# A change to a kernel

A Trainium2 kernel in raw Bass. Each change is traced through the code before it is run; then its result is given, and at the end why.

## The inputs

The reference program's inputs, by name, type and shape:

~~~text
x: float32 [16, 56, 128]
ctx_768: float32 [16, 1500, 96]
L0_attn_W_qkv: float32 [128, 384]
L0_attn_b_qkv: float32 [384]
L0_attn_W_out: float32 [128, 128]
L0_attn_b_out: float32 [128]
L0_xattn_Wq: float32 [128, 1024]
L0_xattn_Wkv: float32 [96, 2048]
L0_xattn_Wproj: float32 [1024, 128]
L0_xattn_bproj: float32 [128]
L0_ffn_gate_w: float32 [8, 128]
L0_ffn_ln_gamma: float32 [128]
L0_ffn_ln_beta: float32 [128]
L0_ffn_fc1s: float32 [8, 512, 128]
L0_ffn_b1s: float32 [8, 512]
L0_ffn_fc2s: float32 [8, 128, 512]
L0_ffn_b2s: float32 [8, 128]
~~~

## The kernel

This version passes the check below. Parts that the changes do not touch are left out, as marked.

~~~python
from contextlib import ExitStack
import concourse.bass as bass
from concourse import mybir
F32 = mybir.dt.float32
F16 = mybir.dt.float16
I32 = mybir.dt.int32
ALU = mybir.AluOpType
ACT = mybir.ActivationFunctionType
X = mybir.AxisListType.X
P = 128
EPS = 1e-5
def decoder_layer(nc, x, ctx_768, W_qkv, b_qkv, W_out, b_out, Wq, Wkv, Wproj, bproj,
                  gate_w, ln_gamma, ln_beta, fc1s, b1s, fc2s, b2s, out):
    B, N, C = x.shape
    L, E = ctx_768.shape[1:]
    H = 16
    DH = C // H
    DK = Wq.shape[1] // H
    T = B * N
    ROWS = H * N
    TILES = ROWS // P
    KP = 125
    KC = L // KP
    GROUPS = 3
    GB = KC // GROUPS
    GW = GB * KP
    NE, F = fc1s.shape[:2]
    FC = F // P
    CAP = T // NE
    TT = T // CAP
    REP = P // NE
    ROUNDS = 7
    SCALE = float(DK) ** -0.5
    ATT = float(C) ** -0.5
    HALF = T // 2
    ctx = ExitStack()
    with ctx:
        def sb(name, shape, dt=F32):
            return ctx.enter_context(nc.sbuf_tensor(name, shape, dt))
        def sem(name):
            return ctx.enter_context(nc.semaphore(name))
        bank = [ctx.enter_context(nc.psum_tensor(f"bank{i}", [P, 512], F32)) for i in range(8)]
        SC = bank[0:3]
        TP = bank[3:5]
        ACC = bank[5]
        MISC = bank[6:8]
        ident = sb("ident", [P, P])
# ... lines 48 to 68 left out
        U = sb("U", [E, H, C])
        first_space = ExitStack()
        def at_first(name, shape, dt=F32):
            return first_space.enter_context(nc.sbuf_tensor(name, shape, dt))
# ... lines 73 to 85 left out
        oT = oT_space.enter_context(nc.sbuf_tensor("oT", [E, B, ROWS], F32))
        early_space = ExitStack()
        def early(name, shape, dt=F32):
            return early_space.enter_context(nc.sbuf_tensor(name, shape, dt))
# ... lines 90 to 95 left out
        xT = early("xT", [C, N])
# ... lines 97 to 107 left out
        aoT = early("aoT", [C, N])
        x1Thi = early("x1Thi", [C, N], F16)
        x1Tlo = early("x1Tlo", [C, N], F16)
        qT = early("qT", [C, N])
        cf = [early(f"cf{i}", [KP, KC, E]) for i in range(2)]
        cs = [early(f"cs{i}", [P, 2, KC, P], F16) for i in range(2)]
        cT = [early(f"cT{i}", [P, 2, KC, P], F16) for i in range(2)]
        qhi = [early(f"qhi{i}", [E, ROWS], F16) for i in range(2)]
        qlo = [early(f"qlo{i}", [E, ROWS], F16) for i in range(2)]
        prob = [early(f"prob{i}", [P, L]) for i in range(2)]
# ... lines 118 to 131 left out
        G = sb("G", [CAP, TT, NE, CAP], F16)
# ... lines 133 to 162 left out
        GT = sb("GT", [CAP, NE, TT, CAP], F16)
# ... lines 164 to 178 left out
        ld_ctx = [sem("ld_ctx0"), sem("ld_ctx1")]
# ... lines 180 to 193 left out
        qT_ready, qblk_ready, arec_scaled, x1Thi_ready, x1Tlo_ready = (sem(n) for n in (
            "qT_ready", "qblk_ready", "arec_scaled", "x1Thi_ready", "x1Tlo_ready"))
        qhi_ready, qlo_ready, cs_ready = (sem(n) for n in ("qhi_ready", "qlo_ready", "cs_ready"))
        cT_ready = [sem("cT0_ready"), sem("cT1_ready")]
        pad_ready = sem("pad_ready")
        sc_full, mx_done, nmax_ready, exp_done = (sem(n) for n in ("sc_full", "mx_done", "nmax_ready", "exp_done"))
        tp_full, pThi_ready, pTlo_ready, pv_done = (sem(n) for n in ("tp_full", "pThi_ready", "pTlo_ready", "pv_done"))
        den_ready, rden_ready, on_ready, oT_full, oT_ready = (sem(n) for n in (
            "den_ready", "rden_ready", "on_ready", "oT_full", "oT_ready"))
        f_pe, f_dve, f_act, f_pool = (sem(n) for n in ("f_pe", "f_dve", "f_act", "f_pool"))
        def count(p, h, per, off):
            return p * (2 * per) + (h * per + off)
        def wait(eng, s, val):
            if isinstance(val, int) and val <= 0:
                return
            eng.wait_ge(s, val)
        USES = [["xT", "qkv", "S", "PT0", "PT1"], ["PV", "aoT", "y", "x1T", "q0", "q1"]]
        READ = {"xT": (xT_ready, 1, 1), "qkv": (qkv_ready, 1, 1), "S": (es_ready, 1, 1),
                "PT0": (aT_ready, 2, 1), "PT1": (aT_ready, 2, 2), "PV": (ao_ready, 1, 1),
                "aoT": (aoT_ready, 1, 1), "y": (x1_ready, 1, 1), "x1T": (x1Tlo_ready, 1, 1),
                "q0": (qlo_ready, 2, 1), "q1": (qlo_ready, 2, 2)}
        def stage(name):
            k = int(name in USES[1])
            return (k, USES[k].index(name)) if name in USES[k] else (None, None)
        def wait_full(eng, p, h, name):
            k, n = stage(name)
            eng.wait_ge(misc_full[k], count(p, h, len(USES[k]), n + 1))
        def wait_bank_read(eng, p, h, name):
            k, n = stage(name)
            s, per, off = READ[USES[k][n - 1]]
            wait(eng, s, count(p, h, per, off if n >= 1 else off - per))
        def batch(p, h):
            return p * 2 + h
        def tp_bank(h, t, k):
            return TP[(3 * (h * TILES + t) + k) % 2]
        def parts(h, t, k):
            i = (h * TILES + t) % len(pThi[k])
            return pThi[k][i], pTlo[k][i]
        M_BANK, U_BANK = [0, 1, 2, 3], [4, 5, 0, 1]
        CONSTS = 20
        LD_SMALL = 5 * 16
        LD_LATE = 5 * 16
        LD_FFN = 2 * 16
        AGGR3 = 4 + 2 * TT
        NORM3 = AGGR3 + TT
        GATE_T = NORM3 + 2
        AGGR4 = GATE_T + 2 * TT
        NORM4 = AGGR4 + TT
        VALS = NORM4 + 5
        FLAG = [VALS + 4 * r + 3 for r in range(ROUNDS)]
        MGE = VALS + 4 * ROUNDS + 1
        MGT = MGE + 1
        V2 = MGT + 4
        SEL = V2 + 3
        G0 = SEL + 8
        YG = G0 + TT + 1
        HB = [YG + 3] + [YG + 4 + 3 * e for e in range(NE - 1)]
        OLO = [YG + 6 + 3 * e for e in range(NE - 1)] + [YG + 5 + 3 * (NE - 1)]
        OUT_READY = [OLO[-1] + 1, OLO[-1] + 2]
        PE_BEFORE_SEARCH = 9
        SEARCH_GROUPS = [3, 3, 2, 2, 2, 2, 2]
        SEARCH = [PE_BEFORE_SEARCH + r + 1 + sum(SEARCH_GROUPS[:r]) for r in range(ROUNDS)]
        VN_FULL = PE_BEFORE_SEARCH + ROUNDS + 2 * NE + 1
        MASK_FULL = VN_FULL + 2
        TOT_FULL = MASK_FULL + 3
        G_FULL = TOT_FULL + 1
        f = G_FULL + TT
        HID = [f] + [f + 1 if e == 1 else f + 3 * (e - 1) for e in range(1, NE)]
        DOWN = [f + 2] + [f + 1 + 3 * e for e in range(1, NE - 1)] + [f + 3 * (NE - 1)]
        SCAT = [f + 5 + 3 * e for e in range(NE - 2)] + [f + 3 * (NE - 1) + 1, f + 3 * (NE - 1) + 2]
        WT0 = 4
        GT0 = WT0 + 2 * NE
        GELU0 = GT0 + TT + 1
        def pass_wait(eng):
            eng.sem_inc(passed, 1)
        blk = ctx.enter_context(nc.Block())
        @blk.sync
        def _(sp):
            sp.dma_start(xin[:, :, :], x.rearrange("b n c -> n b c")).then_inc(ld_x, 16)
            sp.dma_start(wq[:, :], Wq).then_inc(ld_wq, 16)
            sp.dma_start(wkv[:, :], Wkv).then_inc(ld_wkv, 16)
            sp.dma_start(wqkv[:, :], W_qkv).then_inc(ld_qkv, 16)
            sp.dma_start(cf[0][:, :, :], ctx_768[0].rearrange("(p c) e -> p c e", p=KP)).then_inc(ld_ctx[0], 16)
            sp.dma_start(cf[1][:, :, :], ctx_768[1].rearrange("(p c) e -> p c e", p=KP)).then_inc(ld_ctx[1], 16)
            sp.dma_start(wproj[:, :, :], Wproj.rearrange("(a p) c -> p a c", p=P)).then_inc(ld_wproj, 16)
            sp.wait_ge(mu_ready, 8)
            sp.dma_start(fc1[:, :, :], fc1s.rearrange("e (f p) c -> p (e f) c", p=P)).then_inc(ld_ffn, 16)
            sp.dma_start(fc2[:, :, :], fc2s.rearrange("e c f -> c e f")).then_inc(ld_ffn, 16)
            def turn_context(s, turn):
                sp.wait_ge(cs_ready, turn)
                pass_wait(sp)
                sp.dma_start_transpose(cT[s][:, :, :, :].rearrange("p a b k -> p (a b) k"),
                                       cs[s][:, :, :, :].rearrange("p a b k -> p (a b k)")).then_inc(cT_ready[s], 16)
            def load_context(s, b):
                sp.dma_start(cf[s][:, :, :], ctx_768[b].rearrange("(p c) e -> p c e", p=KP)).then_inc(ld_ctx[s], 16)
            with sp.Fori(1, B // 2) as p:
                for h in range(2):
                    turn_context(h, p * 4 + (2 * h - 2))
                    load_context(h, p * 2 + h)
            for h in range(2):
                turn_context(h, 2 * B - 2 + 2 * h)
            sp.wait_ge(oT_ready, B * TILES)
            for h in range(2):
                sp.dma_start(x1p[h * N:(h + 1) * N, :, :], x1[:, h::2, :]).then_inc(ld_late, 16)
            sp.dma_start(gam[:, :], ln_gamma.partition_broadcast(CAP)).then_inc(ld_late, 16)
            sp.dma_start(bet[:, :], ln_beta.partition_broadcast(CAP)).then_inc(ld_late, 16)
            sp.dma_start(b2r[:, :, :], b2s.unsqueeze(0)).then_inc(ld_late, 16)
            o = out.rearrange("b n c -> (b n) c").rearrange("(j t) c -> t j c", t=CAP)
            for g in range(2):
                sp.wait_ge(f_dve, OUT_READY[g])
                sp.dma_start(o[:, 4 * g:4 * g + 4, :], res[:, 4 * g:4 * g + 4, :]).then_inc(stored, 16)
            sp.wait_ge(stored, 32)
        @blk.gpsimd
        def _(pool):
            steps = [0]
            def made(ins):
                steps[0] += 1
                ins.then_inc(const_ready, 1)
            def follows():
                pool.wait_ge(const_ready, steps[0])
# ... lines 314 to 345 left out
            def rstd(p, h, k):
                pool.wait_ge(aggr_done[k], count(p, h, 1, 1))
                pass_wait(pool)
                pool.tensor_scalar(ve[k][:, :], mv[k][:, 1:2], EPS, None, ALU.add).then_inc(eps_done[k], 1)
                pool.wait_ge(eps_done[k], count(p, h, 1, 1))
                pool.tensor_tensor(rs[k][:, :], ve[k][:, :], neghalf[0:N, 0:1], ALU.pow).then_inc(rstd_done[k], 1)
            def bc(ap, shape, axis):
                return ap.unsqueeze(axis).to_broadcast(shape)
            def mask_q(p, h):
                pool.wait_ge(qT_ready, count(p, h, 1, 1))
                pool.tensor_tensor(qblk[:, :, :], bc(qT[:, :], [C, H, N], 1), bc(headmask[:, :], [C, H, N], 2),
                                   ALU.mult).then_inc(qblk_ready, 1)
            def soften(p, h):
                pool.wait_ge(arec_scaled, count(p, h, 1, 1))
                pool.tensor_tensor(en[:, :, :], ep[:, :, :], bc(arec[:, :], [P, TILES, N], 2),
                                   ALU.mult).then_inc(en_ready, 1)
            def split_high(p, h):
                pool.wait_ge(ld_ctx[h], (p + 1) * 16)
                wait(pool, pv_done, count(p, h, TILES, -TILES))
                pass_wait(pool)
                pool.tensor_copy(cs[h][0:KP, 0, :, 0:E], cf[h][:, :, :]).then_inc(cs_ready, 1)
            def split_low(p, h):
                pool.wait_ge(cs_ready, count(p, h, 2, 1))
                pool.tensor_tensor(cs[h][0:KP, 1, :, 0:E], cf[h][:, :, :], cs[h][0:KP, 0, :, 0:E],
                                   ALU.subtract).then_inc(cs_ready, 1)
            def half(p, h, last=False):
                np_, nh = (p, 1) if h == 0 else (p + 1, 0)
                if not last:
                    rstd(p + 1, h, 0)
                split_high(np_, nh)
                rstd(np_, nh, 1)
                if not last:
                    mask_q(p + 1, h)
                split_low(np_, nh)
                if not last:
                    soften(p + 1, h)
            pool.wait_ge(const_ready, CONSTS)
            rstd(0, 0, 0)
            mask_q(0, 0)
            rstd(0, 1, 0)
            pool.wait_ge(pad_ready, 2)
            split_high(0, 0)
            soften(0, 0)
            split_low(0, 0)
# ... lines 390 to 398 left out
            def f_rstd(n, after):
                pool.wait_ge(f_dve, after)
                pool.tensor_scalar(fve[:, :], fmv[:, :, 1], EPS, None, ALU.add).then_inc(f_pool, 1)
                pool.wait_ge(f_pool, n)
                pool.tensor_tensor(frs[:, :], fve[:, :], neghalf[0:CAP, :], ALU.pow).then_inc(f_pool, 1)
# ... lines 404 to 414 left out
            pool.wait_ge(f_pool, 7)
            pool.tensor_tensor(ylo[:, :, :], y1[:, :, :], yhi[:, :, :], ALU.subtract).then_inc(f_pool, 1)
        @blk.tensor
        def _(pe):
            def prep(name, p, h):
                m = MISC[stage(name)[0]]
                wait_bank_read(pe, p, h, name)
                if name == "xT":
                    pe.wait_ge(norm_done[0], count(p, h, 1, 1))
                    pass_wait(pe)
                    ins = pe.transpose(m[:, 0:N], xn[0][:, :], ident[0:N, 0:N])
                elif name == "qkv":
                    pe.wait_ge(xT_ready, count(p, h, 1, 1))
                    pe.matmul(m[:, 0:N], wqkv[:, 0:C], xT[:, :], start=True, stop=True)
                    pe.matmul(m[:, N:2 * N], wqkv[:, C:2 * C], xT[:, :], start=True, stop=True)
                    ins = pe.matmul(m[0:N, P:2 * P], xT[:, :], wqkv[:, 2 * C:3 * C], start=True, stop=True)
                elif name == "S":
                    pe.wait_ge(qkv_ready, count(p, h, 1, 1))
                    pe.wait_ge(qblk_ready, count(p, h, 1, 1))
                    q = qblk[:, :, :].rearrange("c h n -> c (h n)")
                    for t in range(TILES):
                        ins = pe.matmul(m[:, t * N:(t + 1) * N], q[:, t * P:(t + 1) * P], kT[:, :],
                                        start=True, stop=True)
                elif name in ("PT0", "PT1"):
                    pe.wait_ge(en_ready, count(p, h, 1, 1))
                    pass_wait(pe)
                    first = 0 if name == "PT0" else 4
                    for t in range(first, min(first + 4, TILES)):
                        ins = pe.transpose(m[0:N, (t - first) * P:(t - first + 1) * P], en[:, t, :], ident[:, :])
                elif name == "PV":
                    pe.wait_ge(aT_ready, count(p, h, 2, 2))
                    pass_wait(pe)
                    for k in range(H):
                        ins = pe.matmul(m[0:N, k * DH:(k + 1) * DH], aT[:, k * N:(k + 1) * N],
                                        v[:, k * DH:(k + 1) * DH], start=True, stop=True)
                elif name == "aoT":
                    pe.wait_ge(ao_ready, count(p, h, 1, 1))
                    pass_wait(pe)
                    ins = pe.transpose(m[:, 0:N], ao[:, :], ident[0:N, 0:N])
                elif name == "y":
                    pe.wait_ge(aoT_ready, count(p, h, 1, 1))
                    pe.matmul(m[0:N, 0:C], aoT[:, :], wout[:, :], start=True, stop=False)
                    ins = pe.matmul(m[0:N, 0:C], onesrow[:, 0:N], bout[:, :], start=False, stop=True)
                elif name == "x1T":
                    pe.wait_ge(norm_done[1], count(p, h, 1, 1))
                    pass_wait(pe)
                    ins = pe.transpose(m[:, 0:N], xn[1][:, :], ident[0:N, 0:N])
                else:
                    pe.wait_ge(x1Tlo_ready, count(p, h, 1, 1))
                    first = 0 if name == "q0" else H // 2
                    for k in range(H // 2):
                        o = m[0:E, k * N:(k + 1) * N]
                        pe.matmul(o, Mhi[:, first + k, :], x1Thi[:, :], start=True, stop=False)
                        pe.matmul(o, Mhi[:, first + k, :], x1Tlo[:, :], start=False, stop=False)
                        ins = pe.matmul(o, Mlo[:, first + k, :], x1Thi[:, :], start=False, stop=True)
                ins.then_inc(misc_full[stage(name)[0]], 1)
            def scores(p, h, t, k):
                if t == 0 and k == 0:
                    pe.wait_ge(qlo_ready, count(p, h, 2, 2))
                    pe.wait_ge(cT_ready[h], p * 16 + 16)
                wait(pe, exp_done, count(p, h, 3 * TILES, 3 * t + k - 2))
                rows = slice(t * P, (t + 1) * P)
                hi = cT[h][0:E, 0, GB * k:GB * k + GB, 0:KP]
                lo = cT[h][0:E, 1, GB * k:GB * k + GB, 0:KP]
                o = SC[k][:, 0:GW].rearrange("p (b k) -> p b k", k=KP)
                pe.matmul(o, qhi[h][:, rows], hi, start=True, stop=False)
                pe.matmul(o, qhi[h][:, rows], lo, start=False, stop=False)
                pe.matmul(o, qlo[h][:, rows], hi, start=False, stop=True).then_inc(sc_full, 1)
            def turn(p, h, t, k):
                pe.wait_ge(exp_done, count(p, h, 3 * TILES, 3 * t + k + 1))
                wait(pe, pTlo_ready, count(p, h, 3 * TILES, 3 * t + k - 1))
                src = prob[(h * TILES + t) % 2]
                for j in range(GB):
                    c = (GB * k + j) * KP
                    ins = pe.transpose(tp_bank(h, t, k)[0:KP, j * P:(j + 1) * P], src[:, c:c + KP], ident[:, :])
                ins.then_inc(tp_full, 1)
            def weigh(p, h, t, k):
                s = h if t >= 0 else 1 - h
                if k == 0:
                    wait(pe, oT_ready, count(p, h, TILES, t))
                pe.wait_ge(pTlo_ready, count(p, h, 3 * TILES, 3 * t + k + 1))
                o = ACC[:, 0:E]
                pt = parts(h, t, k)
                for j in range(GB):
                    hi, lo = cs[s][0:KP, 0, GB * k + j, 0:E], cs[s][0:KP, 1, GB * k + j, 0:E]
                    pe.matmul(o, pt[0][:, j, :], hi, start=(k == 0 and j == 0), stop=False)
                    pe.matmul(o, pt[0][:, j, :], lo, start=False, stop=False)
                    ins = pe.matmul(o, pt[1][:, j, :], hi, start=False, stop=(k == GROUPS - 1 and j == GB - 1))
                if k == GROUPS - 1:
                    ins.then_inc(pv_done, 1)
            def turn_out(p, h, t):
                pe.wait_ge(on_ready, count(p, h, TILES, t))
                pe.transpose(ACC[0:E, P:2 * P], on[:, :], ident[:, :]).then_inc(oT_full, 1)
            FIRST_STAGE = {(1, "a"): ["xT"], (1, "c"): ["qkv"], (3, "b"): ["S"], (5, "a"): ["PT0"], (5, "c"): ["PT1"]}
            SECOND_STAGE = {(0, "b"): ["aoT"], (1, "b"): ["y"], (2, "b"): ["x1T"], (3, "c"): ["q0"], (4, "c"): ["q1"]}
            FIRST_STAGE[6, "c"] = ["PV"]
            def half(p, h, first=False, last=False, more_first=True):
                np_, nh = (p, 1) if h == 0 else (p + 1, 0)
                def prepare(t, place):
                    for name in FIRST_STAGE.get((t, place), []) if more_first else []:
                        prep(name, p + 1, h)
                    for name in SECOND_STAGE.get((t, place), []) if not last else []:
                        prep(name, np_, nh)
                for t in range(TILES):
                    nxt = (p, h, t + 1) if t < TILES - 1 else (np_, nh, 0)
                    before = not (first and t == 0)
                    more = not (last and t == TILES - 1)
                    if more:
                        scores(*nxt, 0)
                    if before:
                        turn(p, h, t - 1, 2)
                    if more:
                        scores(*nxt, 1)
                    turn(p, h, t, 0)
                    if not (first and t < 2):
                        turn_out(p, h, t - 1)
                    prepare(t, "a")
                    if more:
                        scores(*nxt, 2)
                    turn(p, h, t, 1)
                    if before:
                        weigh(p, h, t - 1, 0)
                    prepare(t, "b")
                    if before:
                        weigh(p, h, t - 1, 1)
                        weigh(p, h, t - 1, 2)
                    prepare(t, "c")
            def turn_weight(g):
                for a in range(4):
                    if g < 2:
                        c = (4 * g + a) * P
                        ins = pe.transpose(bank[g][:, a * P:(a + 1) * P], wq[:, c:c + P], ident[:, :])
                    else:
                        c = (4 * (g - 2) + a) * P
                        ins = pe.transpose(bank[g][:, a * P:a * P + E], wkv[:, c:c + P], ident[0:E, 0:E])
                ins.then_inc(wT_full, 1)
            def make_m(g):
                if g == 0:
                    pe.wait_ge(wT_ready, 4)
                for k in range(4):
                    a, q = 4 * (g // 2) + k, g % 2
                    ins = pe.matmul(bank[M_BANK[g]][:, k * P:k * P + E], wqT[q * DK:(q + 1) * DK, a, :],
                                    wkT[q * DK:(q + 1) * DK, a, :], start=True, stop=True)
                ins.then_inc(mu_full, 1)
            def make_u(g):
                if g == 0:
                    pe.wait_ge(wT_ready, 6)
                    pe.wait_ge(ld_wproj, 16)
                if g >= 2:
                    pe.wait_ge(mu_ready, g - 1)
                    pe.wait_ge(mlo_ready, g - 1)
                for k in range(4):
                    a, q = 4 * (g // 2) + k, g % 2
                    ins = pe.matmul(bank[U_BANK[g]][0:E, k * P:(k + 1) * P], wvT[q * DK:(q + 1) * DK, a, :],
                                    wproj[q * DK:(q + 1) * DK, a, :], start=True, stop=True)
                ins.then_inc(mu_full, 1)
# ... lines 571 to 588 left out
            prep("PT1", 0, 0)
            make_u(0)
            prep("PV", 0, 0)
            prep("xT", 0, 1)
            make_u(1)
            prep("aoT", 0, 0)
            prep("qkv", 0, 1)
            pe.wait_ge(ld_small, LD_SMALL)
            prep("y", 0, 0)
            make_u(2)
            prep("S", 0, 1)
            prep("x1T", 0, 0)
            make_u(3)
            prep("PT0", 0, 1)
            pe.wait_ge(mlo_ready, 4)
            prep("q0", 0, 0)
            prep("PT1", 0, 1)
            prep("q1", 0, 0)
            prep("PV", 0, 1)
            pe.wait_ge(mu_ready, 8)
            for k in range(GROUPS):
                scores(0, 0, 0, k)
            half(0, 0, first=True)
# ... lines 612 to 622 left out
            def done(ins):
                ins.then_inc(f_pe, 1)
# ... lines 625 to 726 left out
            def down(e):
                pe.wait_ge(f_act, GELU0 + e)
                if e >= 1:
                    pe.wait_ge(f_dve, OLO[e - 1])
                o = bank[7][0:CAP, 0:C]
                for a in range(FC):
                    pe.matmul(o, hg[e % 2][:, a, :], fc2T[:, FC * e + a, :], start=(a == 0), stop=False)
                done(pe.matmul(o, onesrow[:, :], b2r[:, e, :], start=False, stop=True))
# ... lines 735 to 754 left out
        def _(act):
# ... lines 756 to 764 left out
            act.preload_act_table(ACT.Exp)
            def copy(o, i):
                return act.activation(o, i, ACT.Copy)
            def turn_weight(g):
                act.wait_ge(wT_full, g + 1)
                b = bank[g][:, :].rearrange("p (a k) -> p a k", k=P)
                if g < 2:
                    copy(wqT[:, 4 * g:4 * g + 4, :], b).then_inc(wT_ready, 1)
                else:
                    w = wkT if g < 4 else wvT
                    copy(w[:, 4 * (g % 2):4 * (g % 2) + 4, :], b[:, :, 0:E]).then_inc(wT_ready, 1)
            def heads(g):
                return slice(8 * (g // 2) + g % 2, 8 * (g // 2) + 8, 2)
            def make_m(g):
                act.wait_ge(mu_full, g + 1)
                act.activation(Mhi[:, heads(g), :], bank[M_BANK[g]][:, :].rearrange("p (a k) -> p a k", k=P)[:, :, 0:E],
                               ACT.Copy, scale=SCALE).then_inc(mu_ready, 1)
            def make_u(g):
                act.wait_ge(mu_full, g + 5)
                copy(U[:, heads(g), :], bank[U_BANK[g]][0:E, :].rearrange("p (a k) -> p a k", k=P)).then_inc(mu_ready, 1)
            def prep(name, p, h):
                if name == "exp":
                    act.wait_ge(es_ready, count(p, h, 1, 1))
                    act.activation(ep[:, :, :], es[:, :, :], ACT.Exp).then_inc(ep_ready, 1)
                    return
                m = MISC[stage(name)[0]]
                wait_full(act, p, h, name)
                if name == "xT":
                    copy(xT[:, :], m[:, 0:N]).then_inc(xT_ready, 1)
                elif name == "x1T":
                    copy(x1Thi[:, :], m[:, 0:N]).then_inc(x1Thi_ready, 1)
                elif name == "PT0":
                    copy(aT[:, 0:4 * P], m[0:N, :]).then_inc(aT_ready, 1)
                elif name == "PT1":
                    copy(aT[:, 4 * P:ROWS], m[0:N, 0:ROWS - 4 * P]).then_inc(aT_ready, 1)
                elif name == "PV":
                    copy(ao[:, :], m[0:N, 0:C]).then_inc(ao_ready, 1)
                elif name == "aoT":
                    copy(aoT[:, :], m[:, 0:N]).then_inc(aoT_ready, 1)
                else:
                    c = HALF * (name == "q1")
                    copy(qhi[h][:, c:c + HALF], m[0:E, 0:HALF]).then_inc(qhi_ready, 1)
            def expo(p, h, t):
                act.wait_ge(nmax_ready, count(p, h, TILES, t + 1))
                i = (h * TILES + t) % 2
                for k in range(GROUPS):
                    act.activation(prob[i][:, k * GW:(k + 1) * GW], SC[k][:, 0:GW], ACT.Exp, bias=nmax[:, 0:1],
                                   accum_out=sum3[i][:, k:k + 1]).then_inc(exp_done, 1)
            def take(p, h, t, k):
                act.wait_ge(tp_full, count(p, h, 3 * TILES, 3 * t + k + 1))
                copy(parts(h, t, k)[0][:, :, :].rearrange("p j k -> p (j k)"), tp_bank(h, t, k)[0:KP, :]).then_inc(pThi_ready, 1)
            def take_out(p, h, t, b):
                act.wait_ge(oT_full, count(p, h, TILES, t))
                copy(oT[:, b, ((t - 1) % TILES) * P:((t - 1) % TILES + 1) * P], ACC[0:E, P:2 * P]).then_inc(oT_ready, 1)
            FIRST_STAGE = {(1, "b"): ["xT"], (3, "c"): ["exp"], (5, "b"): ["PT0"], (6, "a"): ["PT1"]}
            SECOND_STAGE = {(0, "a"): ["PV"], (0, "c"): ["aoT"], (2, "c"): ["x1T"], (4, "a"): ["q0"], (5, "a"): ["q1"]}
            def half(p, h, first=False, last=False, more_first=True):
                np_, nh = (p, 1) if h == 0 else (p + 1, 0)
                def prepare(t, place):
                    for name in FIRST_STAGE.get((t, place), []) if more_first else []:
                        prep(name, p + 1, h)
                    for name in SECOND_STAGE.get((t, place), []) if not last else []:
                        prep(name, np_, nh)
                for t in range(TILES):
                    nxt = (p, h, t + 1) if t < TILES - 1 else (np_, nh, 0)
                    if not (first and t == 0):
                        take(p, h, t - 1, 2)
                    take(p, h, t, 0)
                    if not (first and t < 2):
                        take_out(p, h, t - 1, batch(p, h) - (t < 2))
                    prepare(t, "a")
                    take(p, h, t, 1)
                    prepare(t, "b")
                    if not (last and t == TILES - 1):
                        expo(*nxt)
                    prepare(t, "c")
# ... lines 841 to 851 left out
            prep("PT1", 0, 0)
            make_u(0)
            prep("PV", 0, 0)
            prep("xT", 0, 1)
            make_u(1)
            prep("aoT", 0, 0)
            make_u(2)
            prep("exp", 0, 1)
            prep("x1T", 0, 0)
            make_u(3)
            prep("PT0", 0, 1)
            prep("q0", 0, 0)
            prep("PT1", 0, 1)
            prep("q1", 0, 0)
            expo(0, 0, 0)
            half(0, 0, first=True)
            half(0, 1)
# ... lines 869 to 876 left out
            def done(ins):
                ins.then_inc(f_act, 1)
# ... lines 879 to 902 left out
        def _(dve):
            def bc(ap, shape, axis):
                return ap.unsqueeze(axis).to_broadcast(shape)
            def stats(src, p, h, k):
                wait(dve, norm_done[k], count(p, h, 1, 0))
                pass_wait(dve)
                dve.bn_stats(st[k][:, :], src).then_inc(stats_done[k], 1)
                dve.wait_ge(stats_done[k], count(p, h, 1, 1))
                wait(dve, rstd_done[k], count(p, h, 1, 0))
                pass_wait(dve)
                dve.bn_aggr(mv[k][:, :], st[k][:, :]).then_inc(aggr_done[k], 1)
            def norm(src, p, h, k):
                dve.wait_ge(rstd_done[k], count(p, h, 1, 1))
                dve.tensor_scalar(xn[k][:, :], src, mv[k][:, 0:1], rs[k][:, 0:1], ALU.subtract,
                                  ALU.mult).then_inc(norm_done[k], 1)
            def prep(name, p, h):
                b = batch(p, h)
                k, _ = stage(name)
                if k is not None:
                    m = MISC[k]
                    wait_full(dve, p, h, name)
                if name == "stats1":
                    stats(xin[:, b, :], p, h, 0)
                elif name == "norm1":
                    norm(xin[:, b, :], p, h, 0)
                elif name == "qkv":
                    dve.tensor_scalar(qT[:, :], m[:, 0:N], bq[:, 0:1], None, ALU.add).then_inc(qT_ready, 1)
                    dve.tensor_scalar(kT[:, :], m[:, N:2 * N], bk[:, 0:1], None, ALU.add)
                    dve.tensor_tensor(v[:, :], m[0:N, P:2 * P], bv[:, :], ALU.add).then_inc(qkv_ready, 1)
                elif name == "S":
                    s = m[:, 0:TILES * N].rearrange("p (t n) -> p t n", n=N)
                    dve.tensor_reduce(amax[:, :], s, X, ALU.max, negate=True).then_inc(amax_ready, 1)
                    dve.wait_ge(amax_ready, count(p, h, 1, 1))
                    dve.tensor_tensor(es[:, :, :], s, bc(amax[:, :], [P, TILES, N], 2), ALU.add).then_inc(es_ready, 1)
                elif name == "soft":
                    dve.wait_ge(ep_ready, count(p, h, 1, 1))
                    dve.tensor_reduce(asum[:, :], ep[:, :, :], X, ALU.add).then_inc(asum_ready, 1)
                    dve.wait_ge(asum_ready, count(p, h, 1, 1))
                    dve.reciprocal(arec[:, :], asum[:, :]).then_inc(arec_ready, 1)
                    dve.wait_ge(arec_ready, count(p, h, 1, 1))
                    dve.tensor_scalar(arec[:, :], arec[:, :], ATT, None, ALU.mult).then_inc(arec_scaled, 1)
                elif name == "y":
                    dve.tensor_tensor(x1[:, b, :], m[0:N, 0:C], xin[:, b, :], ALU.add).then_inc(x1_ready, 1)
                    dve.wait_ge(x1_ready, count(p, h, 1, 1))
                    stats(x1[:, b, :], p, h, 1)
                elif name == "norm2":
                    norm(x1[:, b, :], p, h, 1)
                elif name in ("q0", "q1"):
                    k = int(name == "q1")
                    dve.wait_ge(qhi_ready, count(p, h, 2, k + 1))
                    cols = slice(k * HALF, (k + 1) * HALF)
                    dve.tensor_tensor(qlo[h][:, cols], m[0:E, 0:HALF], qhi[h][:, cols],
                                      ALU.subtract).then_inc(qlo_ready, 1)
                elif name == "x1T":
                    dve.wait_ge(x1Thi_ready, count(p, h, 1, 1))
                    dve.tensor_tensor(x1Tlo[:, :], m[:, 0:N], x1Thi[:, :], ALU.subtract).then_inc(x1Tlo_ready, 1)
            def maximum(p, h, t, k):
                dve.wait_ge(sc_full, count(p, h, 3 * TILES, 3 * t + k + 1))
                if k == 0:
                    wait(dve, nmax_ready, count(p, h, TILES, t))
                dve.tensor_reduce(mx3[:, k:k + 1], SC[k][:, 0:GW], X, ALU.max).then_inc(mx_done, 1)
            def maxima(p, h, t):
                dve.wait_ge(mx_done, count(p, h, 3 * TILES, 3 * t + 3))
                wait(dve, exp_done, count(p, h, 3 * TILES, 3 * t))
                dve.tensor_reduce(nmax[:, :], mx3[:, :], X, ALU.max, negate=True).then_inc(nmax_ready, 1)
            def take(p, h, t, k):
                dve.wait_ge(pThi_ready, count(p, h, 3 * TILES, 3 * t + k + 1))
                hi, lo = parts(h, t, k)
                dve.tensor_tensor(lo[:, :, :].rearrange("p j k -> p (j k)"), tp_bank(h, t, k)[0:KP, :],
                                  hi[:, :, :].rearrange("p j k -> p (j k)"),
                                  ALU.subtract).then_inc(pTlo_ready, 1)
            def denominators(p, h, t):
                dve.wait_ge(exp_done, count(p, h, 3 * TILES, 3 * t))
                wait(dve, rden_ready, count(p, h, TILES, t - 1))
                dve.tensor_reduce(den[:, :], sum3[(h * TILES + t - 1) % 2][:, :], X, ALU.add).then_inc(den_ready, 1)
            def invert(p, h, t):
                dve.wait_ge(den_ready, count(p, h, TILES, t))
                wait(dve, on_ready, count(p, h, TILES, t - 1))
                dve.reciprocal(rden[:, :], den[:, :]).then_inc(rden_ready, 1)
            def normalise(p, h, t):
                dve.wait_ge(rden_ready, count(p, h, TILES, t))
                dve.wait_ge(pv_done, count(p, h, TILES, t))
                wait(dve, oT_full, count(p, h, TILES, t - 1))
                dve.tensor_scalar(on[:, :], ACC[:, 0:E], rden[:, 0:1], None,
                                  ALU.mult).then_inc(on_ready, 1)
            FIRST_STAGE = {(0, "a"): ["stats1"], (0, "c"): ["norm1"], (2, "a"): ["qkv"], (3, "c"): ["S"], (4, "a"): ["soft"]}
            SECOND_STAGE = {(1, "c"): ["y"], (2, "a"): ["norm2"], (3, "a"): ["x1T"], (4, "a"): ["q0"], (5, "a"): ["q1"]}
            def half(p, h, first=False, last=False, more_first=True):
                np_, nh = (p, 1) if h == 0 else (p + 1, 0)
                def prepare(t, place):
                    for name in FIRST_STAGE.get((t, place), []) if more_first else []:
                        prep(name, p + 1, h)
                    for name in SECOND_STAGE.get((t, place), []) if not last else []:
                        prep(name, np_, nh)
                for t in range(TILES):
                    nxt = (p, h, t + 1) if t < TILES - 1 else (np_, nh, 0)
                    before = not (first and t == 0)
                    more = not (last and t == TILES - 1)
                    if more:
                        maximum(*nxt, 0)
                    if not (first and t < 2):
                        normalise(p, h, t - 1)
                    if before:
                        denominators(p, h, t)
                    if before:
                        take(p, h, t - 1, 2)
                    if more:
                        maximum(*nxt, 1)
                    if before:
                        invert(p, h, t)
                    if more:
                        maximum(*nxt, 2)
                        maxima(*nxt)
                    prepare(t, "a")
                    take(p, h, t, 0)
                    prepare(t, "b")
                    take(p, h, t, 1)
                    prepare(t, "c")
            for i in range(2):
                dve.memset(cs[i][:, :, :, :].rearrange("p a b k -> p (a b k)").bitcast(mybir.dt.uint32),
                           0).then_inc(pad_ready, 1)
            dve.wait_ge(const_ready, CONSTS)
            dve.wait_ge(ld_x, 16)
            prep("stats1", 0, 0)
            prep("norm1", 0, 0)
            dve.wait_ge(ld_bias, 48)
            def make_m(g):
                dve.wait_ge(mu_ready, g + 1)
                heads = slice(8 * (g // 2) + g % 2, 8 * (g // 2) + 8, 2)
                dve.scalar_tensor_tensor(Mlo[:, heads, :],
                                         bank[M_BANK[g]][:, :].rearrange("p (a k) -> p a k", k=P)[:, :, 0:E],
                                         SCALE, Mhi[:, heads, :], ALU.mult, ALU.subtract).then_inc(mlo_ready, 1)
            prep("qkv", 0, 0)
            prep("stats1", 0, 1)
# ... lines 1037 to 1040 left out
            make_m(2)
            prep("soft", 0, 0)
            make_m(3)
            prep("qkv", 0, 1)
            prep("y", 0, 0)
            prep("S", 0, 1)
            prep("norm2", 0, 0)
            prep("x1T", 0, 0)
            prep("soft", 0, 1)
            prep("q0", 0, 0)
            prep("q1", 0, 0)
# ... lines 1052 to 1067 left out
            def done(ins, at=None):
                n[0] += 1
                ins.then_inc(f_dve, 1)
                assert at is None or at == n[0], (at, n[0])
            def settle():
                dve.wait_ge(f_dve, n[0])
# ... lines 1074 to 1082 left out
            def f_stats(src, at):
                settle()
                for j in range(TT):
                    done(dve.bn_stats(fst[:, j, :], src[:, j, :]))
                settle()
                for j in range(TT):
                    done(dve.bn_aggr(fmv[:, j, :], fst[:, j, :]), at if j == TT - 1 else None)
            def f_norm(dst, src, pool_steps, at):
                dve.wait_ge(f_pool, pool_steps)
                settle()
                for j in range(TT):
                    done(dve.tensor_scalar(dst[:, j, :], src[:, j, :], fmv[:, j, 0:1], frs[:, j:j + 1],
                                           ALU.subtract, ALU.mult), at if j == TT - 1 else None)
# ... lines 1096 to 1164 left out
            def add_b1(e):
                dve.wait_ge(f_pe, HID[e])
                if e >= 2:
                    dve.wait_ge(f_act, GELU0 + e - 2)
                done(dve.tensor_tensor(hb[e % 2][:, :, :], bank[5 + e % 2][:, 0:HALF].rearrange("p (f s) -> p f s", s=CAP),
                                       bc(b1T[:, e, :], [P, FC, CAP], 2), ALU.add), HB[e])
# ... lines 1171 to 1188 left out
_INS = ['x', 'ctx_768', 'L0_attn_W_qkv', 'L0_attn_b_qkv', 'L0_attn_W_out', 'L0_attn_b_out', 'L0_xattn_Wq',
        'L0_xattn_Wkv', 'L0_xattn_Wproj', 'L0_xattn_bproj', 'L0_ffn_gate_w', 'L0_ffn_ln_gamma', 'L0_ffn_ln_beta',
        'L0_ffn_fc1s', 'L0_ffn_b1s', 'L0_ffn_fc2s', 'L0_ffn_b2s']
def kernel(**inputs):
# ... lines 1193 to 1198 left out
    for name in _INS:
        a = _np.ascontiguousarray(inputs[name])
        arrays[f"in_{name}"] = a
        args.append(nc.dram_tensor(f"in_{name}", a.shape, _mybir.dt.from_np(a.dtype), kind="ExternalInput").ap())
    shape = arrays["in_x"].shape
    args.append(nc.dram_tensor("out_0", shape, _mybir.dt.float32, kind="ExternalOutput").ap())
# ... lines 1205 to 1208 left out
~~~

## The check

Each version is built for the chip and then run in the instruction-level simulator with its race detector on. The run must end, and the outputs must be finite and agree with the reference within bounds. A version can fail by a data race, a semaphore race, a deadlock, NaN or inf, wrong values, a read of memory that it has not written, or a refusal by the build. The simulator fills memory that was never written with NaN and refuses most reads of bytes that still belong to an earlier tile.

## Change 1, to the kernel above

~~~diff
--- before.py
+++ after.py
@@ -110,8 +110,8 @@
         x1Tlo = early("x1Tlo", [C, N], F16)
         qT = early("qT", [C, N])
         cf = [early(f"cf{i}", [KP, KC, E]) for i in range(2)]
-        cs = [early(f"cs{i}", [P, 2, KC, P], F16) for i in range(2)]
-        cT = [early(f"cT{i}", [P, 2, KC, P], F16) for i in range(2)]
+        cs = [early(f"cs{i}", [KP, 2, KC, E], F16) for i in range(2)]
+        cT = [early(f"cT{i}", [E, 2, L], F16) for i in range(2)]
         qhi = [early(f"qhi{i}", [E, ROWS], F16) for i in range(2)]
         qlo = [early(f"qlo{i}", [E, ROWS], F16) for i in range(2)]
         prob = [early(f"prob{i}", [P, L]) for i in range(2)]
@@ -194,8 +194,7 @@
         qT_ready, qblk_ready, arec_scaled, x1Thi_ready, x1Tlo_ready = (sem(n) for n in (
             "qT_ready", "qblk_ready", "arec_scaled", "x1Thi_ready", "x1Tlo_ready"))
         qhi_ready, qlo_ready, cs_ready = (sem(n) for n in ("qhi_ready", "qlo_ready", "cs_ready"))
-        cT_ready = [sem("cT0_ready"), sem("cT1_ready")]
-        pad_ready = sem("pad_ready")
+        cThi_ready, cTlo_ready = sem("cThi_ready"), sem("cTlo_ready")
         sc_full, mx_done, nmax_ready, exp_done = (sem(n) for n in ("sc_full", "mx_done", "nmax_ready", "exp_done"))
         tp_full, pThi_ready, pTlo_ready, pv_done = (sem(n) for n in ("tp_full", "pThi_ready", "pTlo_ready", "pv_done"))
         den_ready, rden_ready, on_ready, oT_full, oT_ready = (sem(n) for n in (
@@ -207,10 +206,11 @@
             if isinstance(val, int) and val <= 0:
                 return
             eng.wait_ge(s, val)
-        USES = [["xT", "qkv", "S", "PT0", "PT1"], ["PV", "aoT", "y", "x1T", "q0", "q1"]]
+        USES = [["xT", "qkv", "S", "PT0", "PT1", "c0", "c1"], ["PV", "aoT", "y", "x1T", "c2", "q0", "q1"]]
         READ = {"xT": (xT_ready, 1, 1), "qkv": (qkv_ready, 1, 1), "S": (es_ready, 1, 1),
                 "PT0": (aT_ready, 2, 1), "PT1": (aT_ready, 2, 2), "PV": (ao_ready, 1, 1),
                 "aoT": (aoT_ready, 1, 1), "y": (x1_ready, 1, 1), "x1T": (x1Tlo_ready, 1, 1),
+                "c0": (cTlo_ready, 3, 1), "c1": (cTlo_ready, 3, 2), "c2": (cTlo_ready, 3, 3),
                 "q0": (qlo_ready, 2, 1), "q1": (qlo_ready, 2, 2)}
         def stage(name):
             k = int(name in USES[1])
@@ -279,19 +279,13 @@
             sp.wait_ge(mu_ready, 8)
             sp.dma_start(fc1[:, :, :], fc1s.rearrange("e (f p) c -> p (e f) c", p=P)).then_inc(ld_ffn, 16)
             sp.dma_start(fc2[:, :, :], fc2s.rearrange("e c f -> c e f")).then_inc(ld_ffn, 16)
-            def turn_context(s, turn):
-                sp.wait_ge(cs_ready, turn)
-                pass_wait(sp)
-                sp.dma_start_transpose(cT[s][:, :, :, :].rearrange("p a b k -> p (a b) k"),
-                                       cs[s][:, :, :, :].rearrange("p a b k -> p (a b k)")).then_inc(cT_ready[s], 16)
             def load_context(s, b):
                 sp.dma_start(cf[s][:, :, :], ctx_768[b].rearrange("(p c) e -> p c e", p=KP)).then_inc(ld_ctx[s], 16)
             with sp.Fori(1, B // 2) as p:
                 for h in range(2):
-                    turn_context(h, p * 4 + (2 * h - 2))
+                    sp.wait_ge(cs_ready, count(p, h, 2, -2))
+                    sp.wait_ge(cTlo_ready, count(p, h, GROUPS, -GROUPS))
                     load_context(h, p * 2 + h)
-            for h in range(2):
-                turn_context(h, 2 * B - 2 + 2 * h)
             sp.wait_ge(oT_ready, B * TILES)
             for h in range(2):
                 sp.dma_start(x1p[h * N:(h + 1) * N, :, :], x1[:, h::2, :]).then_inc(ld_late, 16)
@@ -363,10 +357,10 @@
                 pool.wait_ge(ld_ctx[h], (p + 1) * 16)
                 wait(pool, pv_done, count(p, h, TILES, -TILES))
                 pass_wait(pool)
-                pool.tensor_copy(cs[h][0:KP, 0, :, 0:E], cf[h][:, :, :]).then_inc(cs_ready, 1)
+                pool.tensor_copy(cs[h][:, 0, :, :], cf[h][:, :, :]).then_inc(cs_ready, 1)
             def split_low(p, h):
                 pool.wait_ge(cs_ready, count(p, h, 2, 1))
-                pool.tensor_tensor(cs[h][0:KP, 1, :, 0:E], cf[h][:, :, :], cs[h][0:KP, 0, :, 0:E],
+                pool.tensor_tensor(cs[h][:, 1, :, :], cf[h][:, :, :], cs[h][:, 0, :, :],
                                    ALU.subtract).then_inc(cs_ready, 1)
             def half(p, h, last=False):
                 np_, nh = (p, 1) if h == 0 else (p + 1, 0)
@@ -383,7 +377,6 @@
             rstd(0, 0, 0)
             mask_q(0, 0)
             rstd(0, 1, 0)
-            pool.wait_ge(pad_ready, 2)
             split_high(0, 0)
             soften(0, 0)
             split_low(0, 0)
@@ -459,6 +452,12 @@
                     pe.wait_ge(norm_done[1], count(p, h, 1, 1))
                     pass_wait(pe)
                     ins = pe.transpose(m[:, 0:N], xn[1][:, :], ident[0:N, 0:N])
+                elif name in ("c0", "c1", "c2"):
+                    k = int(name[1])
+                    if k == 0:
+                        pe.wait_ge(ld_ctx[h], (p + 1) * 16)
+                    for j in range(GB):
+                        ins = pe.transpose(m[0:E, j * KP:(j + 1) * KP], cf[h][:, GB * k + j, :], ident[0:KP, 0:KP])
                 else:
                     pe.wait_ge(x1Tlo_ready, count(p, h, 1, 1))
                     first = 0 if name == "q0" else H // 2
@@ -471,12 +470,12 @@
             def scores(p, h, t, k):
                 if t == 0 and k == 0:
                     pe.wait_ge(qlo_ready, count(p, h, 2, 2))
-                    pe.wait_ge(cT_ready[h], p * 16 + 16)
+                if t == 0:
+                    pe.wait_ge(cTlo_ready, count(p, h, GROUPS, k + 1))
                 wait(pe, exp_done, count(p, h, 3 * TILES, 3 * t + k - 2))
                 rows = slice(t * P, (t + 1) * P)
-                hi = cT[h][0:E, 0, GB * k:GB * k + GB, 0:KP]
-                lo = cT[h][0:E, 1, GB * k:GB * k + GB, 0:KP]
-                o = SC[k][:, 0:GW].rearrange("p (b k) -> p b k", k=KP)
+                hi, lo = cT[h][:, 0, k * GW:(k + 1) * GW], cT[h][:, 1, k * GW:(k + 1) * GW]
+                o = SC[k][:, 0:GW]
                 pe.matmul(o, qhi[h][:, rows], hi, start=True, stop=False)
                 pe.matmul(o, qhi[h][:, rows], lo, start=False, stop=False)
                 pe.matmul(o, qlo[h][:, rows], hi, start=False, stop=True).then_inc(sc_full, 1)
@@ -496,7 +495,7 @@
                 o = ACC[:, 0:E]
                 pt = parts(h, t, k)
                 for j in range(GB):
-                    hi, lo = cs[s][0:KP, 0, GB * k + j, 0:E], cs[s][0:KP, 1, GB * k + j, 0:E]
+                    hi, lo = cs[s][:, 0, GB * k + j, :], cs[s][:, 1, GB * k + j, :]
                     pe.matmul(o, pt[0][:, j, :], hi, start=(k == 0 and j == 0), stop=False)
                     pe.matmul(o, pt[0][:, j, :], lo, start=False, stop=False)
                     ins = pe.matmul(o, pt[1][:, j, :], hi, start=False, stop=(k == GROUPS - 1 and j == GB - 1))
@@ -505,9 +504,10 @@
             def turn_out(p, h, t):
                 pe.wait_ge(on_ready, count(p, h, TILES, t))
                 pe.transpose(ACC[0:E, P:2 * P], on[:, :], ident[:, :]).then_inc(oT_full, 1)
-            FIRST_STAGE = {(1, "a"): ["xT"], (1, "c"): ["qkv"], (3, "b"): ["S"], (5, "a"): ["PT0"], (5, "c"): ["PT1"]}
-            SECOND_STAGE = {(0, "b"): ["aoT"], (1, "b"): ["y"], (2, "b"): ["x1T"], (3, "c"): ["q0"], (4, "c"): ["q1"]}
-            FIRST_STAGE[6, "c"] = ["PV"]
+            FIRST_STAGE = {(1, "c"): ["xT"], (2, "b"): ["qkv"], (3, "b"): ["S"], (5, "a"): ["PT0"], (5, "c"): ["PT1"],
+                           (6, "b"): ["PV", "c0"]}
+            SECOND_STAGE = {(0, "a"): ["aoT"], (0, "c"): ["c1", "y"], (2, "a"): ["x1T"], (2, "c"): ["c2"],
+                            (3, "c"): ["q0"], (4, "c"): ["q1"]}
             def half(p, h, first=False, last=False, more_first=True):
                 np_, nh = (p, 1) if h == 0 else (p + 1, 0)
                 def prepare(t, place):
@@ -589,22 +589,26 @@
             prep("PT1", 0, 0)
             make_u(0)
             prep("PV", 0, 0)
-            prep("xT", 0, 1)
+            prep("c0", 0, 0)
             make_u(1)
             prep("aoT", 0, 0)
-            prep("qkv", 0, 1)
+            prep("c1", 0, 0)
             pe.wait_ge(ld_small, LD_SMALL)
             prep("y", 0, 0)
+            prep("xT", 0, 1)
             make_u(2)
+            prep("x1T", 0, 0)
+            prep("qkv", 0, 1)
+            prep("c2", 0, 0)
+            make_u(3)
             prep("S", 0, 1)
-            prep("x1T", 0, 0)
-            make_u(3)
-            prep("PT0", 0, 1)
             pe.wait_ge(mlo_ready, 4)
             prep("q0", 0, 0)
+            prep("PT0", 0, 1)
+            prep("q1", 0, 0)
             prep("PT1", 0, 1)
-            prep("q1", 0, 0)
             prep("PV", 0, 1)
+            prep("c0", 0, 1)
             pe.wait_ge(mu_ready, 8)
             for k in range(GROUPS):
                 scores(0, 0, 0, k)
@@ -793,6 +797,9 @@
                     copy(xT[:, :], m[:, 0:N]).then_inc(xT_ready, 1)
                 elif name == "x1T":
                     copy(x1Thi[:, :], m[:, 0:N]).then_inc(x1Thi_ready, 1)
+                elif name in ("c0", "c1", "c2"):
+                    k = int(name[1])
+                    copy(cT[h][:, 0, k * GW:(k + 1) * GW], m[0:E, 0:GW]).then_inc(cThi_ready, 1)
                 elif name == "PT0":
                     copy(aT[:, 0:4 * P], m[0:N, :]).then_inc(aT_ready, 1)
                 elif name == "PT1":
@@ -816,8 +823,10 @@
             def take_out(p, h, t, b):
                 act.wait_ge(oT_full, count(p, h, TILES, t))
                 copy(oT[:, b, ((t - 1) % TILES) * P:((t - 1) % TILES + 1) * P], ACC[0:E, P:2 * P]).then_inc(oT_ready, 1)
-            FIRST_STAGE = {(1, "b"): ["xT"], (3, "c"): ["exp"], (5, "b"): ["PT0"], (6, "a"): ["PT1"]}
-            SECOND_STAGE = {(0, "a"): ["PV"], (0, "c"): ["aoT"], (2, "c"): ["x1T"], (4, "a"): ["q0"], (5, "a"): ["q1"]}
+            FIRST_STAGE = {(2, "a"): ["xT"], (3, "c"): ["exp"], (5, "b"): ["PT0"], (6, "a"): ["PT1"],
+                           (6, "c"): ["PV", "c0"]}
+            SECOND_STAGE = {(0, "b"): ["aoT"], (1, "a"): ["c1"], (2, "b"): ["x1T"], (3, "a"): ["c2"], (4, "a"): ["q0"],
+                            (5, "a"): ["q1"]}
             def half(p, h, first=False, last=False, more_first=True):
                 np_, nh = (p, 1) if h == 0 else (p + 1, 0)
                 def prepare(t, place):
@@ -852,17 +861,22 @@
             prep("PT1", 0, 0)
             make_u(0)
             prep("PV", 0, 0)
-            prep("xT", 0, 1)
+            prep("c0", 0, 0)
             make_u(1)
             prep("aoT", 0, 0)
+            prep("c1", 0, 0)
+            prep("xT", 0, 1)
             make_u(2)
+            prep("x1T", 0, 0)
+            prep("c2", 0, 0)
+            make_u(3)
             prep("exp", 0, 1)
-            prep("x1T", 0, 0)
-            make_u(3)
+            prep("q0", 0, 0)
             prep("PT0", 0, 1)
-            prep("q0", 0, 0)
+            prep("q1", 0, 0)
             prep("PT1", 0, 1)
-            prep("q1", 0, 0)
+            prep("PV", 0, 1)
+            prep("c0", 0, 1)
             expo(0, 0, 0)
             half(0, 0, first=True)
             half(0, 1)
@@ -953,6 +967,11 @@
                     cols = slice(k * HALF, (k + 1) * HALF)
                     dve.tensor_tensor(qlo[h][:, cols], m[0:E, 0:HALF], qhi[h][:, cols],
                                       ALU.subtract).then_inc(qlo_ready, 1)
+                elif name in ("c0", "c1", "c2"):
+                    k = int(name[1])
+                    dve.wait_ge(cThi_ready, count(p, h, GROUPS, k + 1))
+                    dve.tensor_tensor(cT[h][:, 1, k * GW:(k + 1) * GW], m[0:E, 0:GW],
+                                      cT[h][:, 0, k * GW:(k + 1) * GW], ALU.subtract).then_inc(cTlo_ready, 1)
                 elif name == "x1T":
                     dve.wait_ge(x1Thi_ready, count(p, h, 1, 1))
                     dve.tensor_tensor(x1Tlo[:, :], m[:, 0:N], x1Thi[:, :], ALU.subtract).then_inc(x1Tlo_ready, 1)
@@ -985,8 +1004,9 @@
                 wait(dve, oT_full, count(p, h, TILES, t - 1))
                 dve.tensor_scalar(on[:, :], ACC[:, 0:E], rden[:, 0:1], None,
                                   ALU.mult).then_inc(on_ready, 1)
-            FIRST_STAGE = {(0, "a"): ["stats1"], (0, "c"): ["norm1"], (2, "a"): ["qkv"], (3, "c"): ["S"], (4, "a"): ["soft"]}
-            SECOND_STAGE = {(1, "c"): ["y"], (2, "a"): ["norm2"], (3, "a"): ["x1T"], (4, "a"): ["q0"], (5, "a"): ["q1"]}
+            FIRST_STAGE = {(0, "a"): ["stats1"], (0, "c"): ["norm1"], (2, "b"): ["qkv"], (3, "c"): ["S"], (4, "a"): ["soft"]}
+            SECOND_STAGE = {(0, "a"): ["c0"], (1, "a"): ["y", "c1"], (1, "c"): ["norm2"], (2, "b"): ["x1T"],
+                            (3, "a"): ["c2"], (4, "a"): ["q0"], (5, "a"): ["q1"]}
             def half(p, h, first=False, last=False, more_first=True):
                 np_, nh = (p, 1) if h == 0 else (p + 1, 0)
                 def prepare(t, place):
@@ -1018,9 +1038,6 @@
                     prepare(t, "b")
                     take(p, h, t, 1)
                     prepare(t, "c")
-            for i in range(2):
-                dve.memset(cs[i][:, :, :, :].rearrange("p a b k -> p (a b k)").bitcast(mybir.dt.uint32),
-                           0).then_inc(pad_ready, 1)
             dve.wait_ge(const_ready, CONSTS)
             dve.wait_ge(ld_x, 16)
             prep("stats1", 0, 0)
@@ -1041,11 +1058,14 @@
             make_m(2)
             prep("soft", 0, 0)
             make_m(3)
+            prep("c0", 0, 0)
+            prep("c1", 0, 0)
+            prep("y", 0, 0)
+            prep("norm2", 0, 0)
             prep("qkv", 0, 1)
-            prep("y", 0, 0)
+            prep("x1T", 0, 0)
+            prep("c2", 0, 0)
             prep("S", 0, 1)
-            prep("norm2", 0, 0)
-            prep("x1T", 0, 0)
             prep("soft", 0, 1)
             prep("q0", 0, 0)
             prep("q1", 0, 0)
~~~

### Trace

1. Hunks in order.
- `cs` becomes `[KP, 2, KC, E]` and `cT` becomes `[E, 2, L]`, both F16.
- `cT_ready[2]` and `pad_ready` go; `cThi_ready` and `cTlo_ready` come.
- `USES` and `READ` gain c0 and c1 in MISC[0], c2 in MISC[1].
- SP loses `turn_context`, which held a `cs_ready` wait; `load_context` gets its own `cs_ready` and `cTlo_ready` waits.
- Pool's splits write whole `cs` and lose the `pad_ready` wait.
- PE gains fp32 transposes of `cf`; `scores` waits on `cTlo_ready`; `weigh` indexes the new `cs`.
- The stage tables and prologues of PE, ACT and DVE are reordered; DVE loses two memsets of `cs`.

2. Shapes. SEARCH and the tables use seven tiles, so ROWS = 896 and N = 56. HALF = 448 = 8N gives T = 896 and B = 16. Three groups of GW columns, each within a 512-fp32 bank, are consistent with GB = 4, GW = 500 and L = 1500. A c-transpose takes `cf[h][:, GB*k+j, :]`, [125, E], with `ident[0:KP, 0:KP]`, and fills `m[0:E, j*125:(j+1)*125]`, so four end at column 500, inside one 2 KiB bank. ACT and DVE may read that PSUM, and DVE's second operand `cT[..0..]` is in SBUF, so only one tensor input is from PSUM. Column k·500+j·125+p of `cT` is context row p of chunk 4k+j, the same order that `turn` and `weigh` use. Legal, and the mapping holds.

3. Do removed pads leave unwritten bytes? `cs` has no columns beyond E and no partitions beyond KP, and each `cT` chunk is filled for E partitions before `scores` reads it. No pad is left to read.

4. MISC[0] order. In a steady half H, with X the next batch and Y the one after, PE runs c1(X) at (0,c), xT(Y) (1,c), qkv (2,b), S (3,b), PT0 (5,a), PT1 (5,c), c0(Y) (6,b). That is the `USES[0]` order. xT(0,1) has n = 0, so it waits `cTlo_ready` for count(0,1,3,-1) = 2, which is c1(0,0). c0 waits `aT_ready`, c1 waits c0's `cTlo_ready`. DVE reads after `cThi_ready`, so ACT and DVE do not overlap on the bank.

5. MISC[1] order: PV(Y) at (6,b), then in the next half aoT, y, x1T, c2, q0, q1. q0 waits `cTlo_ready` for 3 per batch. This agrees with `USES[1]`, and the prologue has the same order.

6. Does c0(p+1,h) overwrite `cT[h]` under `scores(p,h,...)`? `scores(p,h,6,*)` is issued at t=5. ACT reaches c0 at (6,c), after its own `expo(p,h,6)`, which waited on maxima built from all three `sc_full` counts. DVE writes low only after `cThi_ready`. Ordered.

7. Reload of `cf`. At p=1, h=0 SP waits `cs_ready` for 4-2 = 2 and `cTlo_ready` for 6-3 = 3: both splits of (0,0) and all its transposes. At p=1, h=1 the values are 4 and 6. At p=7, h=1 they are 28 and 42, the splits and turns of (6,1). Every old reader precedes the load.

8. Cycle among PE, ACT and DVE? At t=0 PE's c1(X) needs DVE c0 at (0,a), which needs scores(1,2), issued earlier, and ACT's c0 from the half before. At t=1 PE xT(Y) needs DVE c1 at (1,a), which needs ACT c1 after `take(1,0)`; turn(1,0) was issued earlier. At t=2 PE c2 waits for DVE x1T at (2,b), behind qkv(Y), already issued on PE. At t=3 q0 waits for c2 at (3,a). No cycle in the steady half.

9. Prologue. DVE now runs y, norm2, then qkv(0,1). norm2 needs Pool's rstd(0,0,1); Pool's mask_q(0,1) needs qkv(0,1). Their Pool order lies in lines 390 to 398, which are left out; nothing is concluded from it.

10. Who orders `weigh`'s reads of `cs` after Pool's writes? `weigh` waits only on `oT_ready` and `pTlo_ready`. Formerly `scores` waited `cT_ready[h]`, raised by the DMA that `turn_context` issued after `sp.wait_ge(cs_ready, turn)`; for the last batch that turn was 2B-2+2 = 32, both splits of (7,1). That chain is gone, and `cTlo_ready` descends from `cf`, not from `cs`.

11. Does another chain replace it in a middle half? Pool runs `split_low(np_, nh)` and then `soften(p + 1, h)`. PE's PT0(Y) at (5,a) waits `en_ready`, raised by that `soften`. The Trainium skill's GPSIMD page says each core serves its own partitions of every instruction in turn, and an instruction completes when all eight are done; so the increment comes after `split_low` on all of them. PE's `weigh` for X comes in the following half. Ordered, through this chain.

12. First batch: `split_low(0,0)` comes after `soften(0,0)`. PT0(0,1), issued before any `weigh`, needs the later `soften(0,1)`, so this one is covered if the hidden lines call it after, as its dependence on a later batch suggests.

13. Last batch (7,1). It is split in Pool's `half(7, 0, last=True)`, since `p + 1` = 8 does not exist. The body then is `split_high(7,1)`, `rstd(7,1,1)`, `split_low(7,1)`. The high part is covered: rstd gives `rstd_done[1]`, norm2 gives `norm_done[1]`, and PE's x1T waits on it. The low part is Pool's last instruction before the f stage, and `mask_q` and `soften` are skipped. Its increment takes `cs_ready` to 32.

14. Who waits for 32? SP's loop ends at 28. Pool's own `split_low` waits for 31. No printed PE, ACT or DVE line names `cs_ready`. PE's `weigh(7,1,0,0)` reads `cs[1][:, 1, ...]` after `pTlo_ready`, whose ancestors are scores, exp and transposes; those descend from `qlo_ready` and `cTlo_ready`, and from Pool's rstd, which precedes `split_low`. Nothing orders the read after the write. The PE tail at lines 612 to 622 is left out, so a wait there cannot be excluded, but none is printed.

15. Effect in time: Pool probably finishes well before PE's half (7,1) reads, so values would likely be right; the accesses are still unordered, and the race detector works on order.

16. Weighing. Banks, shapes, `cT` reuse and reloads close. The prologue's Pool order is unseen. The strongest printed fault is the lost `cs_ready` chain to `weigh` for the last batch's low half: a read in SBUF that no semaphore puts after Pool's write. The forecast is a data race on `cs[1]`.

Verdict before the run: it fails with a data race (chance of passing: 33 in 100).

### Result

The version failed with a data race.

~~~text
RaceCondition: Single-core race (core 0)
READ(cs1) without proper synchronization with prior op WRITE(cs1) which is Pool instruction #153, but this READ is only synchronized with Pool instructions through #152.
Prior Instruction I-290 :  PL TensorTensor wait:S[cs_ready]>=31 out=[dt.float16@cs1_set+1152:[[2304, 125], [1, 1152]]] in=[dt.float32@cf1_set:[[1152, 125], [1, 1152]], dt.float16@cs1_set:[[2304, 125], [1, 1152]]] op=AluOpType.subtract  update:S[cs_ready]++1
Current Instruction I-3950 :  PE Matmult out=[dt.float32@bank5_set:[[512, 128], [1, 96]]] in=[dt.float16@cs1_set+1152:[[2304, 125], [1, 96]], dt.float16@pThi0_1_set:[[512, 125], [1, 128]]] start_tensor_calc=False stop_tensor_calc=False tile_size=(128, 128) tile_position=(0, 0) 
~~~

## Trying a fix

Steps 10, 13 and 14 found this: Pool #153, the `split_low` write waiting for `cs_ready` 31, is I-290; I-3950 is the `weigh` matmul reading `cs1`, ordered only through #152. A wait in `weigh` for both splits repairs every batch.

~~~diff
--- before.py
+++ after.py
@@ -492,4 +492,6 @@
                 if k == 0:
                     wait(pe, oT_ready, count(p, h, TILES, t))
+                    if t == 0:
+                        pe.wait_ge(cs_ready, count(p, h, 2, 2))
                 pe.wait_ge(pTlo_ready, count(p, h, 3 * TILES, 3 * t + k + 1))
                 o = ACC[:, 0:E]
~~~

At (7, 1) the new wait asks for 32, exactly the increment of `split_low`, so the matmul follows the write. The splits finish without needing that batch's `weigh`, which rules out a cycle in the printed code. Later `cs_ready` increments come from Pool in order, as under SP's old waits. The remaining risk is a fault in the left-out tail or final stage that the race hid; the late message makes that a modest one. Chance of passing: 88 in 100.

The patched version passed the check.

The run confirms the repair in the simulator; the patched version was not run on a chip. The patch cures the fault: a direct wait, at the first tile of each batch, puts `weigh` after both splits. It gives up no part of the change; it also holds the first matmul of each batch, which reads only the high half of `cs`, until the low half is written. No other printed place needs mending.

## Why change 1 failed

The deciding rule is that another engine's read must be ordered after the write by a semaphore, directly or through a chain of them. Before the change, SP's wait on `cs_ready` in `turn_context`, and then PE's wait on `cT_ready[h]` in `scores`, gave that order. The Trainium skill's overview says that the engines synchronize only through semaphores and calls unsynced concurrent access a real hazard, so a chip lacks the order too. The failing version was not run on a chip, so whether its values would be wrong there is not known.

The trace in hindsight. Steps 13 and 14 decided it, and the report confirms their pair. Step 10's account of the lost `cT_ready` chain is also right, and its 32 recounts with B = 16. The counts in step 7 (2, 3; 4, 6; 28, 42) recount correctly. One premise in step 2 is false: the seven in `SEARCH` is `ROUNDS = 7`, not a count of tiles; the stage tables, whose t reaches 6, show at least seven tiles. B = 16 does not depend on it, since HALF = 8N and T = B * N give it for any N, and the report's stride of 1152 and count of 96 give KC = 12, hence GB = 4, GW = 500 and L = 1500. Steps 9, 12, 13 and 14 rested on left-out lines, step 13 for the call of Pool's `half` with `last=True`; the report settles step 14's doubt about a wait in the PE tail, as far as this read goes. The pass of the patched version also shows that the prologue order left open in step 9 does not deadlock in the simulator.

To carry over. When a change removes a transfer or another instruction whose completion semaphore another engine waited on, list every buffer that semaphore ordered indirectly, and check the final batch, where a substitute chain through later work may be skipped.
